# A change to a kernel

A Trainium2 kernel in raw Bass. Each change is traced through the code before it is run; then its result is given, and at the end why.

## The inputs

The reference program's inputs, by name, type and shape:

~~~text
L0_attn_x: float32 [2, 1024, 128]
L0_attn_W_qkv: float32 [384, 128]
L0_attn_W_out: float32 [128, 128]
L0_ffn_W1: float32 [8, 128, 512]
L0_ffn_b1: float32 [8, 512]
L0_ffn_W2: float32 [8, 512, 128]
L0_ffn_b2: float32 [8, 128]
L0_c: float32 [2, 128]
L0_wmod: float32 [128, 768]
~~~

## The kernel

This version passes the check below. Parts that the changes do not touch are left out, as marked.

~~~python
from contextlib import ExitStack
import concourse.bass as bass
from concourse import mybir
F32 = mybir.dt.float32
F16 = mybir.dt.float16
I32 = mybir.dt.int32
ALU = mybir.AluOpType
ACT = mybir.ActivationFunctionType
AX = mybir.AxisListType
P = 128
B, L, E = 2, 1024, 128
HEADS = 16
D = E // HEADS
CHUNK = 32
HALF = 4
HALVES = L // (P * HALF)
STEPS = B * HALVES
TILES = B * L // P
CPT = P // CHUNK
CPH = HALF * CPT
HG = P // CHUNK
GROUPS = HEADS // HG
GW = HG * D + HG
NUM = HG * D
OW = GROUPS * GW
EXPERTS = 8
FF = 512
FC = FF // P
SLOTS = TILES + EXPERTS - 1
PLACES = TILES
NO_PLACE = EXPERTS * PLACES
LN_EPS = 1e-5
SCALE = float(D) ** -0.5
RSQRT_SEED = float(0x5F3759DF)
W = HALF * P
SPREAD = 32.0
def build(nc, x_d, wqkv_d, wout_d, w1_d, b1_d, w2_d, b2_d, c_d, wmod_d, out_d):
    rows_d = nc.dram_tensor("rows_x1_h2", (B * L, 2 * E), F32, kind="Internal").ap()
    with ExitStack() as ctx:
        def sb(name, shape, dtype=F32):
            return ctx.enter_context(nc.sbuf_tensor(name, [P, *shape], dtype))
        def sem(name):
            return ctx.enter_context(nc.semaphore(name))
        ps = ctx.enter_context(nc.psum_tensor("ps", [P, 8, 512], F32))
# ... lines 45 to 58 left out
        row_mod = sb("row_mod", [B, 4, E])
        gates = sb("gates", [B, 2, E])
        row_cb1 = sb("row_cb1", [B, E])
        w1 = sb("w1", [EXPERTS + 1, FF])
        w2 = sb("w2", [EXPERTS + 1, FC, E])
        b1_rows = sb("b1_rows", [P])
        b1 = sb("b1", [(EXPERTS + 1) * FC])
        b2_pair = sb("b2_pair", [EXPERTS, E])
        ident = sb("ident", [P])
        before = sb("before", [P], F16)
# ... lines 69 to 80 left out
        den_mask = sb("den_mask", [HG])
        def two(name, shape, dtype=F32):
            return [sb(f"{name}{h}", shape, dtype) for h in range(2)]
        def one(name, shape, dtype=F32):
            return [sb(name, shape, dtype)] * 2
# ... lines 86 to 93 left out
        rs_b = sb("rs_b", [TILES])
        xn = two("xn", [HALF, E])
        part_a = sb("part_a", [5 * W + CPH * HG * CHUNK])
        h_t, e_q, e_k, k_t, e_kt_rows = [[part_a[:, k * W:(k + 1) * W]] * 2 for k in range(5)]
# ... lines 98 to 102 left out
        q_t = [arena[:, h * W:(h + 1) * W] for h in range(2)]
        q_hi = two("q_hi", [W], F16)
        q_lo = two("q_lo", [W], F16)
        k_hi = one("k_hi", [W], F16)
        k_lo = one("k_lo", [W], F16)
        kx_all = sb("kx_all", [2, 2, CPH, HG, CHUNK], F16)
        kx_hi = [kx_all[:, 0, h, :, :, :] for h in range(2)]
        kx_lo = [kx_all[:, 1, h, :, :, :] for h in range(2)]
        k_tok = two("k_tok", [HALF, P])
        v_tok = two("v_tok", [HALF, GROUPS, GW])
        vx = [arena[:, 2 * W + h * CPH * OW:2 * W + (h + 1) * CPH * OW]
              .rearrange("p (c g n) -> p c g n", c=CPH, g=GROUPS) for h in range(2)]
# ... lines 115 to 117 left out
        b2 = part[0][:, :, :, :].rearrange("p t c o -> p (t c o)")[:, 0:(EXPERTS + 1) * E] \
            .rearrange("p (e d) -> p e d", d=E)
        state = two("state", [HALF + 1, OW])
        den = two("den", [HEADS])
        rden = two("rden", [HEADS])
        heads_out = one("heads_out", [HALF, E])
        a_t = one("a_t", [W])
# ... lines 125 to 128 left out
        gate_sgn = a_t[0][:, :].rearrange("p (b k e) -> p b k e", b=B, k=2)
        rt_s = two("rt_s", [2 * HALF])
        rt_t = two("rt_t", [2 * HALF])
        rt_i = two("rt_i", [2 * HALF], I32)
        rt_f = two("rt_f", [2 * HALF])
        rt_m = two("rt_m", [2 * HALF])
        rt_g = sb("rt_g", [TILES])
        rt_r = two("rt_r", [2 * HALF])
        rt_k = two("rt_k", [2 * HALF])
        rt_i2 = sb("rt_i2", [2 * HALF], I32)
        rt_i3 = sb("rt_i3", [2 * HALF], I32)
        onehot = sb("onehot", [TILES, EXPERTS], F16)
        earlier = sb("earlier", [STEPS - 1, EXPERTS], F16)
        rank_sb = sb("rank_sb", [HALF, EXPERTS])
        rank8 = two("rank8", [2 * HALF, EXPERTS])
        oh_place = two("oh_place", [2 * HALF, P], F16)
        oh_token = two("oh_token", [2 * HALF, P], F16)
        table = sb("table", [P])
        table16 = sb("table16", [P], F16)
        total = sb("total", [EXPERTS])
        tot_i = sb("tot_i", [EXPERTS], I32)
        tiles_of = sb("tiles_of", [EXPERTS])
        ends = two("ends", [EXPERTS])
        passed = sb("passed", [SLOTS, EXPERTS])
        weighed = sb("weighed", [SLOTS, EXPERTS])
        slot_g = sb("slot_g", [SLOTS])
        slot_b = sb("slot_b", [SLOTS])
        slot_c = sb("slot_c", [SLOTS])
        slot_gi = sb("slot_gi", [SLOTS], I32)
        slot_gm = sb("slot_gm", [SLOTS], I32)
        pick = sb("pick", [SLOTS], F16)
        tok_f = sb("tok_f", [SLOTS])
        tok_e = sb("tok_e", [SLOTS])
        src_f = sb("src_f", [SLOTS])
        src_i = sb("src_i", [SLOTS], I32)
        dst_f = sb("dst_f", [SLOTS])
        dst_i = sb("dst_i", [SLOTS], I32)
        second = sb("second", [SLOTS])
        first = sb("first", [SLOTS])
        got = arena[:, :].rearrange("p (n a e) -> p n a e", n=SLOTS, a=2)
        h_row = two("h_row", [E])
        h_hi = two("h_hi", [P], F16)
        h_lo = two("h_lo", [P], F16)
        w1_now = [flat[:, k * 2 * FF:(k + 1) * 2 * FF].bitcast(F16).rearrange("p (x a f) -> p x a f", x=2, a=2)
                  for k in range(2)]
        hid = [part[0][:, :, :, :].rearrange("p t c o -> p (t c o)")[:, k * 2 * FF:(k + 1) * 2 * FF]
               .rearrange("p (x c t) -> p x c t", x=2, c=FC) for k in range(2)]
        b2_now = kx_all[:, :, :, :, :, :].rearrange("p a h c k m -> p (a h c k m)").bitcast(F32)[:, 0:SLOTS * E] \
            .rearrange("p (n e) -> p n e", n=SLOTS)
        b1_now = sb("b1_now", [SLOTS, 2 * FC])
        y_b = sb("y_b", [E])
        gate_a = sb("gate_a", [E])
        gate_b = sb("gate_b", [E])
        y_g = sb("y_g", [E])
        done = got[:, :, 0, :]
        in_small = sem("in_small")
        in_x0 = sem("in_x0")
        in_x = sem("in_x")
        in_w1 = sem("in_w1")
        in_w2 = sem("in_w2")
        in_b2 = sem("in_b2")
        const = sem("const")
        masks = sem("masks")
        setup_pe = sem("setup_pe")
        setup_act = sem("setup_act")
        setup_dve = sem("setup_dve")
        dve_cols = sem("dve_cols")
        dve_gates = sem("dve_gates")
        dve_stats = sem("dve_stats")
        b2_ready = sem("b2_ready")
        dve_xn = sem("dve_xn")
        pool_xn = sem("pool_xn")
        pe_xT = sem("pe_xT")
        pe_q = sem("pe_q")
        pe_k = sem("pe_k")
        pe_vT = sem("pe_vT")
        pe_kv = sem("pe_kv")
        pe_vx = sem("pe_vx")
        pe_qk = sem("pe_qk")
        pe_ds = sem("pe_ds")
        pe_o = sem("pe_o")
# ... lines 210 to 231 left out
        dve_sm = sem("dve_sm")
        dve_st = sem("dve_st")
        dve_ao = sem("dve_ao")
        dve_x1 = sem("dve_x1")
        dve_h2 = sem("dve_h2")
        dve_perm = sem("dve_perm")
        pool_oh = sem("pool_oh")
        pool_v = sem("pool_v")
        dve_oh = sem("dve_oh")
        dve_v = sem("dve_v")
        dve_run = sem("dve_run")
        pe_total = sem("pe_total")
        dve_pick = sem("dve_pick")
        pe_slots = sem("pe_slots")
        dve_slots = sem("dve_slots")
        rows_out = sem("rows_out")
        gathered_even = sem("gathered_even")
        gathered_odd = sem("gathered_odd")
        gathered = (gathered_even, gathered_odd)
        act_row = sem("act_row")
        pe_hT = sem("pe_hT")
        act_hT = sem("act_hT")
        act_w1hi = sem("act_w1hi")
        pool_w1lo = sem("pool_w1lo")
        act_bias = sem("act_bias")
        dve_w1 = sem("dve_w1")
        dve_hlo = sem("dve_hlo")
        pe_w1 = sem("pe_w1")
        act_hid = sem("act_hid")
        dve_hid = sem("dve_hid")
        pe_y2 = sem("pe_y2")
        y_free = sem("y_free")
        dve_done = sem("dve_done")
        scattered = sem("scattered")
        turns = sem("turns")
        def wait_alone(eng, semaphore, value):
            eng.wait_ge(semaphore, value)
            eng.sem_inc(turns, 1)
        TURNS = range(-1, STEPS + 1)
        def parts_of(u):
            return u + 1 < STEPS, 0 <= u < STEPS, u > 0
        def banks_of(s):
            return (3, 2, 0, 1, 5) if s == 0 else (3, 2, 3, 2, 3)
        block = ctx.enter_context(nc.Block())
        @block.sync
        def _(sp):
            with nc.allow_non_contiguous_dma(reason="rows of experts"):
                sp.dma_start(x_all[:, 0:HALF, :], x_d[0:W, :].rearrange("(t p) e -> p t e", p=P)).then_inc(in_x0, 16)
                sp.dma_start(c_rows[0:B, :], c_d).then_inc(in_small, 16)
                sp.dma_start(wqkv[:, :, :], wqkv_d.rearrange("(g o) e -> o g e", o=P)).then_inc(in_small, 16)
                sp.dma_start(wmod[:, :], wmod_d).then_inc(in_small, 16)
                sp.dma_start(wout[:, :], wout_d).then_inc(in_small, 16)
                sp.dma_start(b1_rows[0:EXPERTS * FC, :], b1_d.rearrange("e (c p) -> (e c) p", p=P)).then_inc(in_small, 16)
                sp.dma_start(x_all[:, HALF:, :], x_d[W:, :].rearrange("(t p) e -> p t e", p=P)).then_inc(in_x, 16)
                sp.dma_start(b2[:, 0:EXPERTS, :], b2_d.rearrange("e d -> (e d)").partition_broadcast(P)
                             .rearrange("p (e d) -> p e d", d=E)).then_inc(in_b2, 16)
                sp.dma_start(b2[:, EXPERTS, :], b2_d[0, :].partition_broadcast(P)).then_inc(in_b2, 16)
                w1_v = w1_d.rearrange("e d f -> d e f")
                w2_v = w2_d.rearrange("e (c p) d -> p e c d", p=P)
                for e in range(EXPERTS):
                    sp.dma_start(w1[:, e, :], w1_v[:, e, :]).then_inc(in_w1, 16)
                    sp.dma_start(w2[:, e, :, :], w2_v[:, e, :, :]).then_inc(in_w2, 16)
                sp.dma_start(w1[:, EXPERTS, :], w1_v[:, 0, :]).then_inc(in_w1, 16)
                sp.dma_start(w2[:, EXPERTS, :, :], w2_v[:, 0, :, :]).then_inc(in_w2, 16)
                for s in range(STEPS):
                    sp.wait_ge(dve_h2, s + 1)
                    if s:
                        sp.wait_ge(rows_out, 16 * s)
                    sp.dma_start(rows_d[s * W:(s + 1) * W, :].rearrange("(t p) c -> p t c", p=P),
                                 rows[s % 2][:, :, :, :].rearrange("p t a e -> p t (a e)")).then_inc(rows_out, 16)
                sp.wait_ge(rows_out, 16 * STEPS)
        @block.gpsimd
        def _(pool):
# ... lines 305 to 332 left out
            def floor(y, f, i, m):
                g.tensor_copy(i, y)
                pool.drain()
                g.tensor_copy(f, i)
                pool.drain()
                g.tensor_tensor(m, f, y, ALU.subtract)
                pool.drain()
                g.tensor_scalar(m, m, 0.0, None, ALU.is_gt)
                pool.drain()
                g.tensor_tensor(f, f, m, ALU.subtract)
                pool.drain()
            def rest(x, f, divisor, out, m):
                g.tensor_scalar(m, f, -float(divisor), None, ALU.mult)
                pool.drain()
                g.tensor_tensor(out, x, m, ALU.add)
                pool.drain()
            def expert_of(c):
# ... lines 350 to 370 left out
                for j in range(HALF):
                    last = g.tensor_tensor(earlier[:, c + 1, :], earlier[:, c if j == 0 else c + 1, :],
                                           onehot[:, c * HALF + j, :], ALU.add)
                    if j < HALF - 1:
# ... lines 375 to 400 left out
            def norm_x(s):
                if s >= 2:
                    pool.wait_ge(pe_xT, s - 1)
                for j in range(HALF):
                    t = s * HALF + j
                    last = g.tensor_scalar(xn[s % 2][:, j, :], x_all[:, t, :], mean_var[:, t, 0:1], rstd[:, t:t + 1],
                                           ALU.subtract, ALU.mult)
                last.then_inc(pool_xn, 1)
# ... lines 409 to 428 left out
            def gather(n):
                if n >= 2:
                    pool.wait_ge(gathered[n % 2], 16 * (n // 2))
                g.indirect_dma_start(out=got[:, n, :, :].rearrange("p a e -> p (a e)"), out_offset=None,
                                     in_=rows_d, in_offset=bass.IndirectOffsetOnAxis(ap=src_i[:, n:n + 1], axis=0)
                                     ).then_inc(gathered[n % 2], 16)
            ahead = 4
            for n in range(ahead):
                gather(n)
            for n in range(SLOTS):
                if n + ahead < SLOTS:
                    gather(n + ahead)
                pool.wait_ge(dve_done, n + 1)
                g.indirect_dma_start(out=out_d, out_offset=bass.IndirectOffsetOnAxis(ap=dst_i[:, n:n + 1], axis=0),
                                     in_=done[:, n, :], in_offset=None, bounds_check=B * L - 1, oob_is_err=False
                                     ).then_inc(scattered, 16)
            pool.wait_ge(scattered, 16 * SLOTS)
        @block.scalar
        def _(act):
            a = nc.scalar
            act.wait_ge(setup_pe, 1)
            a.activation(silu_tmp[:, :], ps[:, 0, 0:B], ACT.Exp, scale=-1.0)
            a.activation(c_t[:, :], ps[:, 0, 0:B], ACT.Copy).then_inc(setup_act, 1)
            a.activation(w_t[:, :], ps[:, 1, 0:3 * E], ACT.Copy)
            a.activation(wo_t[:, :], ps[:, 2, 0:E], ACT.Copy)
            a.activation(b1[:, 0:EXPERTS * FC], ps[:, 3, 0:EXPERTS * FC], ACT.Copy, scale=SPREAD ** 2)
            a.activation(b1[:, EXPERTS * FC:], ps[:, 3, 0:FC], ACT.Copy, scale=SPREAD ** 2).then_inc(setup_act, 1)
            act.wait_ge(dve_cols, 1)
            def spread_values(s, f):
                act.wait_ge(pe_vx, s * CPT + f + 1)
                a.activation(vx[s % 2][:, 4 * f:4 * f + 4, :, 0:NUM].rearrange("p c g n -> p (c g) n"),
                             ps[:, 2 + f % 2, :].rearrange("p (c n) -> p c n", n=NUM), ACT.Copy).then_inc(act_vx, 1)
            def high_parts(s):
                act.wait_ge(dve_q, s + 1)
                a.activation(q_hi[s % 2][:, :], q_t[s % 2][:, :], ACT.Copy, scale=SPREAD).then_inc(act_qhi, 1)
                act.wait_ge(dve_k, s + 1)
                a.activation(k_hi[s % 2][:, :], k_t[s % 2][:, :], ACT.Copy, scale=SPREAD).then_inc(act_khi, 1)
            for u in TURNS:
                has_a, has_b, has_c = parts_of(u)
                s, h, b = u + 1, (u + 1) % 2, (u + 1) // HALVES
                c = u - 1
                if has_c and has_b:
                    act.wait_ge(pe_aT, c + 1)
                    if c == 0:
                        act.wait_ge(dve_gates, 1)
                    a.activation(a_t[0][:, :], ps[:, 6, :], ACT.Copy).then_inc(act_aT, 1)
                elif has_c:
                    for n in range(2):
                        act.wait_ge(pe_aT, c + 1 + n)
                        a.activation(a_t[0][:, n * 2 * P:(n + 1) * 2 * P], ps[:, 2 - 2 * n, 0:2 * P],
                                     ACT.Copy).then_inc(act_aT, 1)
                if has_a:
                    act.wait_ge(pe_xT, s + 1)
                    bank_q, bank_k, bank_v, *bank_kv = banks_of(s)
                    a.activation(h_t[h][:, :], ps[:, 2, :], ACT.Identity, scale=col_ca1[:, b:b + 1],
                                 bias=col_sa[:, b:b + 1]).then_inc(act_h, 1)
                    act.wait_ge(pe_q, s + 1)
                    if s:
                        act.wait_ge(dve_q, s)
                    a.activation(e_q[h][:, :], ps[:, bank_q, :], ACT.Exp)
                    a.activation(q_t[h][:, :], ps[:, bank_q, :], ACT.Relu).then_inc(act_eq, 1)
                    act.wait_ge(pe_k, s + 1)
                    if s:
                        act.wait_ge(dve_klo, s)
                    a.activation(e_k[h][:, :], ps[:, bank_k, :], ACT.Exp)
                    a.activation(k_t[h][:, :], ps[:, bank_k, :], ACT.Relu).then_inc(act_ek, 1)
                    if s == 0:
                        high_parts(s)
                    act.wait_ge(pe_vT, s + 1)
                    if s == 0:
                        act.wait_ge(masks, 1)
                    else:
                        act.wait_ge(pe_vx, s * CPT)
                    for k in range(HG):
                        last = a.activation(vx_t[h][:, :, k, :], ps[:, bank_v, :].rearrange("p (c m) -> p c m", m=CHUNK),
                                            ACT.Copy, scale=head_mask[:, k:k + 1])
                    last.then_inc(act_vTx, 1)
                    if s:
                        high_parts(s)
                    for n in range(2):
# ... lines 509 to 513 left out
                        a.activation(e_kt[h][:, two_tiles, :], kv[:, :, 0:P], ACT.Exp)
                        a.activation(k_tok[h][:, two_tiles, :], kv[:, :, 0:P], ACT.Relu)
                        for t in range(2):
                            last = a.activation(v_tok[h][:, 2 * n + t, :, 0:NUM],
                                                kv[:, t, P:].rearrange("p (g c) -> p g c", g=GROUPS), ACT.Copy)
                        last.then_inc(act_vt, 1)
                if u == 3:
                    act.wait_ge(in_w1, 16 * (EXPERTS + 1))
                    act.wait_ge(dve_kt, 2 * STEPS)
                    a.activation(w1_parts[:, :, 0, :], w1[:, :, :], ACT.Copy, scale=SPREAD).then_inc(act_w1hi, 1)
                if u >= 2 and u - 2 < STEPS - 2:
                    act.wait_ge(pe_rank, u - 1)
                    if u > 2:
                        act.wait_ge(pool_v, u - 2)
                    a.activation(rank_sb[:, :, :].rearrange("p t e -> p (t e)"), ps[:, 6, 0:HALF * EXPERTS],
                                 ACT.Copy).then_inc(act_rank, 1)
                if has_a:
                    spread_values(s, 0)
                    spread_values(s, 1)
                    if s:
                        act.wait_ge(dve_klo, s + 1)
                        for k in range(HG):
                            last = a.activation(kx_lo[h][:, :, k, :],
                                                k_lo[h][:, :].rearrange("p (c m) -> p c m", m=CHUNK),
                                                ACT.Copy, scale=head_mask[:, k:k + 1])
                        last.then_inc(act_kx, 1)
                    spread_values(s, 2)
                    spread_values(s, 3)
            def stage_biases(n):
                expert = act.value_load(slot_gm[0:1, bass.ds(n, 1)], min_val=0, max_val=EXPERTS - 1)
                a.activation(b1_now[:, bass.ds(n, 1), :].rearrange("p a c -> p (a c)"),
                             b1[:, bass.ds(expert * FC, 2 * FC)], ACT.Copy)
                a.activation(b2_now[:, bass.ds(n, 1), :].rearrange("p a e -> p (a e)"),
                             b2_pair[:, bass.ds(expert, 1), :].rearrange("p a e -> p (a e)"), ACT.Copy).then_inc(act_bias, 1)
            def row(n, k):
                a.activation(h_row[k][:, :], got[:, bass.ds(n, 1), 1, :].rearrange("p a e -> p (a e)"),
                             ACT.Copy).then_inc(act_row, 1)
            def column(k):
                a.activation(h_hi[k][:, :], ps[:, 6 + k, 0:P], ACT.Copy, scale=SPREAD).then_inc(act_hT, 1)
            def relu_first(n, k):
                for c in range(FC):
                    last = a.activation(hid[k][:, 0, c, :], ps[:, 2 * k, c * P:(c + 1) * P], ACT.Relu,
                                        bias=b1_now[:, bass.ds(n, 1), c])
                last.then_inc(act_hid, 1)
            act.wait_ge(dve_slots, 1)
            act.wait_ge(b2_ready, 1)
            stage_biases(0)
            for n in range(2):
                act.wait_ge(gathered[n], 16)
                row(n, n)
                act.wait_ge(pe_hT, n + 1)
                column(n)
            stage_biases(1)
            act.drain()
            with act.Fori(0, SLOTS // 2 - 1) as i:
                for k in range(2):
                    n = i * 2 + k
                    wait_alone(act, gathered[k], i * 16 + 32)
                    row(n + 2, k)
                    wait_alone(act, pe_w1, n * 2 + 1)
                    relu_first(n, k)
                    stage_biases(n + 2)
                    wait_alone(act, pe_hT, n + 3)
                    wait_alone(act, pe_w1, n * 2 + 2)
                    column(k)
            for n in range(SLOTS - SLOTS % 2 - 2, SLOTS):
                k = n % 2
                if n + 2 < SLOTS:
                    act.wait_ge(gathered[k], 16 * (n // 2 + 2))
                    row(n + 2, k)
                act.wait_ge(pe_w1, 2 * n + 1)
                relu_first(n, k)
                if n + 2 < SLOTS:
                    stage_biases(n + 2)
                    act.wait_ge(pe_hT, n + 3)
                    act.wait_ge(pe_w1, 2 * n + 2)
                    column(k)
        @block.vector
        def _(dve):
            v = nc.vector
            order = dve.drain
            def statistics(src, stats_of, means):
                for j, x in enumerate(src):
                    v.bn_stats(out=stats_of[:, j, :], in_=x)
                order()
                for j in range(len(src)):
                    v.bn_aggr(out=means[:, j, :], in_=stats_of[:, j, :])
                order()
            def root_seed(means, r, x):
                v.tensor_scalar(x, means[:, :, 1], LN_EPS, None, ALU.add)
                order()
                v.tensor_scalar(r.bitcast(I32), x.bitcast(I32), -0.5, RSQRT_SEED, ALU.mult, ALU.add)
                order()
            def root_steps(r, x, steps):
                ra, rb = rs_a[:, 0:x.shape[1]], rs_b[:, 0:x.shape[1]]
                for _ in range(steps):
                    v.scalar_tensor_tensor(ra, r, -0.5, x, ALU.mult, ALU.mult)
                    order()
                    v.tensor_tensor(rb, ra, r, ALU.mult)
                    order()
                    v.scalar_tensor_tensor(r, rb, 1.5, r, ALU.add, ALU.mult)
                    order()
            dve.wait_ge(in_x0, 16)
            statistics([x_all[:, j, :] for j in range(HALF)], stats, mean_var)
            root_seed(mean_var[:, 0:HALF, :], rstd[:, 0:HALF], var[:, 0:HALF])
            root_steps(rstd[:, 0:HALF], var[:, 0:HALF], 3)
            dve.wait_ge(setup_act, 1)
# ... lines 621 to 655 left out
            def make_gates():
# ... lines 657 to 668 left out
                order()
                v.tensor_tensor(gates[:, :, :, :], gate_abs[:, :, :, :], gate_sgn[:, :, :, :], ALU.mult)
                order()
                v.tensor_scalar(gates[:, :, 1, :], gates[:, :, 1, :], 0.5, None, ALU.mult)
                dve.wait_ge(setup_act, 2)
                v.tensor_tensor(wo_g[:, :, :], gates[:, :, 0, :], wo_t[:, :].unsqueeze(1).broadcast_to([P, B, E]),
                                ALU.mult).then_inc(dve_gates, 1)
            def mask_attention(s, r):
                dve.wait_ge(pe_qk, GROUPS * s + r + 1)
                if s and r == 0:
                    dve.wait_ge(pe_o, HALF * s)
                v.tensor_tensor(attn[s % 2][:, r, :, :], ps[:, r % 2, :].rearrange("p (c l) -> p c l", l=CHUNK),
                                causal[:, :].unsqueeze(1).broadcast_to([P, CPH, CHUNK]),
                                ALU.mult).then_inc(dve_at, 1)
            def mask_sums(s, j):
                h = s % 2
                dve.wait_ge(pe_ds, HALF * s + j + 1)
                v.tensor_tensor(part[h][:, j, :, :].rearrange("p (a c) o -> p a c o", a=2),
                                ps[:, 4:6, 0:2 * OW].rearrange("p a (c o) -> p a c o", c=2),
                                state_mask[:, :].unsqueeze(1).unsqueeze(1).broadcast_to([P, 2, 2, OW]),
                                ALU.mult).then_inc(dve_sm, 1)
                order()
                before_tile = state[h][:, j, :] if (j or s % HALVES == 0) else state[1 - h][:, HALF, :]
                v.tensor_tensor(state[h][:, j + 1, :], before_tile, part[h][:, j, CPT - 1, :],
                                ALU.add).then_inc(dve_st, 1)
# ... lines 694 to 706 left out
            def scale_x1(c):
                for j in range(HALF):
                    v.scalar_tensor_tensor(xn2[:, j, :], rows[c % 2][:, j, 0, :], mean_var2[:, j, 0:1],
                                           row_cb1[:, c // HALVES, :], ALU.subtract, ALU.mult)
            def make_h2(c):
                for j in range(HALF):
                    last = v.scalar_tensor_tensor(rows[c % 2][:, j, 1, :], xn2[:, j, :], rstd2[:, j:j + 1],
                                                  row_mod[:, c // HALVES, 1, :], ALU.mult, ALU.add)
                last.then_inc(dve_h2, 1)
            for u in TURNS:
# ... lines 717 to 727 left out
                if has_c:
# ... lines 729 to 732 left out
                    if has_b:
                        v.tensor_tensor(rows[hc][:, :, 0, :], ps[:, 7, :].rearrange("p (t e) -> p t e", e=E),
                                        x_all[:, c * HALF:(c + 1) * HALF, :], ALU.add).then_inc(dve_x1, 1)
                    else:
                        for n in range(2):
                            dve.wait_ge(pe_y, c + 1 + n)
# ... lines 739 to 743 left out
                if has_b:
                    mask_attention(u, 1)
                if has_c and not late:
                    root_seed(mean_var2[:, :, :], rstd2[:, :], var[:, 0:HALF])
                    root_steps(rstd2[:, :], var[:, 0:HALF], 1)
                if has_b:
                    mask_sums(u, 1)
                    order()
                if has_c and not late:
                    root_steps(rstd2[:, :], var[:, 0:HALF], 2)
                if has_b:
# ... lines 755 to 758 left out
                if has_a:
# ... lines 760 to 763 left out
                    v.scalar_tensor_tensor(k_t[h][:, :], e_k[h][:, :], 1.0, k_t[h][:, :], ALU.min,
                                           ALU.add).then_inc(dve_k, 1)
                if has_c and not late:
                    scale_x1(c)
                if has_b:
                    mask_sums(u, 2)
                if has_b:
                    mask_attention(u, 3)
                if has_c and not late:
                    if not has_b:
                        order()
# ... lines 775 to 889 left out
            v.tensor_tensor(slot_c[:, :], iota_row[:, 0:SLOTS], slot_b[:, :], ALU.subtract)
            v.tensor_scalar(slot_gm[:, :], slot_gi[:, :], EXPERTS - 1, None, ALU.bitwise_and)
            dve.wait_ge(pe_perm, STEPS - 1)
            v.tensor_tensor(table16[:, :], table[:, :], ps[:, 4, 0:P], ALU.add)
            order()
            v.scalar_tensor_tensor(slot_c[:, :], slot_g[:, :], float(PLACES), slot_c[:, :], ALU.mult, ALU.add)
            order()
            v.tensor_scalar(pick[:, :], slot_c[:, :], part_f[:, 0:1], None, ALU.is_equal).then_inc(dve_pick, 1)
            dve.wait_ge(pe_slots, 1)
            v.tensor_copy(tok_f[:, :], ps[:, 2, 0:SLOTS])
            order()
            v.tensor_scalar(tok_e[:, :], tok_f[:, :], 0.5, part_far[:, 0:1], ALU.is_lt, ALU.mult)
            v.tensor_scalar(src_f[:, :], tok_f[:, :], -1.0, 0.0, ALU.add, ALU.max)
            v.tensor_scalar(second[:, :], tok_f[:, :], L + 0.5, None, ALU.is_gt)
            v.tensor_scalar(first[:, :], tok_f[:, :], L + 0.5, None, ALU.is_lt)
            order()
            v.tensor_copy(src_i[:, :], src_f[:, :])
            v.tensor_tensor(dst_f[:, :], tok_e[:, :], src_f[:, :], ALU.add)
            order()
            v.tensor_copy(dst_i[:, :], dst_f[:, :]).then_inc(dve_slots, 1)
            order()
            v.memset(den[0][:, :], 0.0).then_inc(y_free, 2)
            def stage_w1(n, k):
                expert = dve.value_load(slot_gm[0:1, bass.ds(n, 1)], min_val=0, max_val=EXPERTS - 1)
                v.tensor_copy(w1_now[k][:, :, :, :], w1_parts[:, bass.ds(expert, 2), :, :]).then_inc(dve_w1, 1)
            def low_part(n, k):
                dve.wait_ge(act_hT, n + 1)
                v.scalar_tensor_tensor(h_lo[k][:, :], ps[:, 6 + k, 0:P], SPREAD, h_hi[k][:, :], ALU.mult,
                                       ALU.subtract).then_inc(dve_hlo, 1)
            def relu_second(n, k):
                dve.wait_ge(act_bias, n + 1)
                dve.wait_ge(pe_w1, n * 2 + 2)
                for c in range(FC):
                    last = v.tensor_scalar(hid[k][:, 1, c, :], ps[:, 2 * k + 1, c * P:(c + 1) * P],
                                           b1_now[:, bass.ds(n, 1), FC + c], 0.0, ALU.add, ALU.max)
                last.then_inc(dve_hid, 1)
            def gate_of(n):
                v.tensor_scalar(gate_a[:, :], gates[:, 1, 1, :], second[:, bass.ds(n, 1)], None, ALU.mult)
                order()
                v.scalar_tensor_tensor(gate_b[:, :], gates[:, 0, 1, :], first[:, bass.ds(n, 1)], gate_a[:, :],
                                       ALU.mult, ALU.add)
            def finish(n, k):
                dve.wait_ge(pe_y2, n + 1)
                v.scalar_tensor_tensor(y_b[:, :], ps[:, 4 + k, 0:E], 1.0 / SPREAD ** 2,
                                       b2_now[:, bass.ds(n, 1), :].rearrange("p a e -> p (a e)"),
                                       ALU.mult, ALU.add).then_inc(y_free, 1)
                order()
                v.tensor_tensor(y_g[:, :], y_b[:, :], gate_b[:, :], ALU.mult)
                order()
                x1 = got[:, bass.ds(n, 1), 0, :].rearrange("p a e -> p (a e)")
                v.tensor_tensor(x1, y_g[:, :], x1, ALU.add).then_inc(dve_done, 1)
            def slot(n, k):
                stage_w1(n + 2, k)
                gate_of(n)
                low_part(n + 2, k)
                relu_second(n + 1, 1 - k)
                finish(n, k)
            dve.wait_ge(pool_w1lo, 1)
            dve.wait_ge(pe_y, STEPS + 1)
            for n in range(2):
                stage_w1(n, n)
                low_part(n, n)
            relu_second(0, 0)
            with dve.Fori(0, SLOTS // 2 - 1) as i:
                slot(i * 2, 0)
                slot(i * 2 + 1, 1)
            for n in range(SLOTS - SLOTS % 2 - 2, SLOTS - 1):
                if n + 2 < SLOTS:
                    slot(n, n % 2)
                else:
                    gate_of(n)
                    relu_second(n + 1, (n + 1) % 2)
                    finish(n, n % 2)
            gate_of(SLOTS - 1)
            finish(SLOTS - 1, 0)
        @block.tensor
        def _(pe):
            def mm(out, lhsT, rhs, start=True, stop=True, **k):
                return nc.tensor.matmul(out, lhsT, rhs, start=start, stop=stop, **k)
            def tr(out, src, n=P):
                return nc.tensor.transpose(out, src, ident[0:n, 0:n])
            pe.wait_ge(const, 1)
            pe.wait_ge(in_small, 80)
            tr(ps[:, 0, 0:B], c_rows[0:B, :], B)
            for k in range(3):
                tr(ps[:, 1, k * P:(k + 1) * P], wqkv[:, k, :])
            tr(ps[:, 2, 0:P], wout[:, :])
            tr(ps[:, 3, 0:EXPERTS * FC], b1_rows[0:EXPERTS * FC, :], EXPERTS * FC).then_inc(setup_pe, 1)
            def chunk_attention(s, r):
                h, i = s % 2, GROUPS * s + r
                if r == 0:
                    pe.wait_ge(dve_qlo, s + 1)
                    pe.wait_ge(dve_kx, s + 1)
                    if s:
                        pe.wait_ge(act_kx, s)
                if i >= 2:
                    pe.wait_ge(dve_at, i - 1)
                rp = slice(r * CHUNK, (r + 1) * CHUNK)
                for c in range(CPH):
                    o = ps[:, r % 2, c * CHUNK:(c + 1) * CHUNK]
                    cs = slice(c * CHUNK, (c + 1) * CHUNK)
                    hi = kx_hi[h][rp, c, :, :].rearrange("p k m -> p (k m)")
                    lo = kx_lo[h][rp, c, :, :].rearrange("p k m -> p (k m)")
                    mm(o, hi, q_hi[h][rp, cs], stop=False)
# ... lines 994 to 996 left out
            def chunk_sums(s, j):
                h = s % 2
                if j == 0:
                    pe.wait_ge(dve_kt, 2 * s + 2)
                if HALF * s + j:
                    pe.wait_ge(dve_sm, HALF * s + j)
                for c in range(CPT):
                    n = (c + 1) * CHUNK
                    last = mm(ps[:, 4 + c // 2, (c % 2) * OW:(c % 2 + 1) * OW], k_tok[h][0:n, j, :],
                              v_tok[h][0:n, j, :, :].rearrange("p g c -> p (g c)"))
                last.then_inc(pe_ds, 1)
            def outputs(s, j):
# ... lines 1009 to 1015 left out
                elif j == 0:
                    if s == 0:
                        pe.wait_ge(dve_gates, 1)
                    elif s >= 2:
                        pe.wait_ge(act_rank, s - 1)
                    else:
                        pe.wait_ge(act_aT, s)
                elif s >= 3:
                    pe.wait_ge(dve_perm, s - 2)
                elif s:
                    pe.wait_ge(dve_x1, s)
                at_start = state[h][:, j, :] if (j or s % HALVES == 0) else state[1 - h][:, HALF, :]
                mm(ps[:, bank, 0:OW], q_t[h][:, j * P:(j + 1) * P], at_start, stop=False, skip_group_check=True)
                for c in range(1, CPT):
# ... lines 1030 to 1037 left out
                last.then_inc(pe_o, 1)
            def ranks(bank, first, n, c):
                out = ps[:, bank, 0:n * EXPERTS].rearrange("p (t e) -> p t e", e=EXPERTS)
                mm(out, before[:, :], onehot[:, first:first + n, :], stop=False, skip_group_check=True)
                for j in range(n - 1):
                    mm(out[:, j + 1:, :], ones[:, :],
                       onehot[:, first + j:first + j + 1, :].broadcast_to([P, n - 1 - j, EXPERTS]),
                       start=False, skip_group_check=True)
                mm(out, ones[:, :], earlier[:, c:c + 1, :].broadcast_to([P, n, EXPERTS]),
                   start=False, skip_group_check=True).then_inc(pe_rank, 1)
            def places(bank, k, n):
                for j in range(n):
                    last = mm(ps[:, bank, 0:P], oh_token[k][:, j, :], oh_place[k][:, j, :], start=(j == 0),
                              stop=(j == n - 1))
                last.then_inc(pe_perm, 1)
            def outputs_transposed(s, j):
                pe.wait_ge(dve_ao, HALF * s + j + 1)
                t = tr(ps[:, 2 - 2 * (j // 2), (j % 2) * P:(j % 2 + 1) * P], heads_out[s % 2][:, j, :])
                if j % 2:
                    t.then_inc(pe_aT, 1)
            def spread(s, f):
                if s == 0 and f < 2:
                    pe.wait_ge(act_vTx, 1)
                elif f < 2:
                    pe.wait_ge(act_vt, 2 * s + f + 1)
                else:
                    pe.wait_ge(act_vx, s * CPT + f - 1)
                for i in range(4):
                    last = tr(ps[:, 2 + f % 2, i * P:(i + 1) * P], vx_t[s % 2][:, 4 * f + i, :, :].rearrange("p k m -> p (k m)"))
                last.then_inc(pe_vx, 1)
            def by_token(s, n):
                for t in range(2):
                    j = 2 * n + t
                    last = mm(ps[:, banks_of(s)[3 + n], t * 256:t * 256 + 256], h_t[s % 2][:, j * P:(j + 1) * P], w_t[:, E:])
                last.then_inc(pe_kv, 1)
            for u in TURNS:
# ... lines 1074 to 1080 left out
                if u == 0:
                    spread(0, 2)
                    spread(0, 3)
                if has_c and has_b:
                    pe.wait_ge(dve_ao, HALF * (c + 1))
                    for j in range(HALF):
# ... lines 1087 to 1090 left out
                if has_c:
                    for j in range(HALF):
                        if has_b:
                            bank, place, count = 7, j, 1
                        else:
                            bank, place, count = 3 - 2 * (j // 2), j % 2, 1 + j // 2
                        pe.wait_ge(act_aT, c + count)
                        last = mm(ps[:, bank, place * P:(place + 1) * P], a_t[0][:, j * P:(j + 1) * P],
                                  wo_g[:, c // HALVES, :])
                        if j == HALF - 1 or not has_b and j == 1:
                            last.then_inc(pe_y, 1)
                if u < 0:
# ... lines 1103 to 1106 left out
                if has_a:
                    if s == 0:
                        pe.wait_ge(setup_act, 2)
                        pe.wait_ge(dve_xn, 1)
                    else:
                        pe.wait_ge(pool_xn, s)
                        pe.wait_ge(act_vx, CPT * s - 1)
# ... lines 1114 to 1152 left out
                if u == 3:
                    pe.wait_ge(pool_v, 1)
                    pe.wait_ge(dve_x1, u)
                    places(7, 0, HALF)
                if u >= 2 and u - 2 < STEPS - 2:
                    pe.wait_ge(pool_oh, u - 1)
                    ranks(6, (u - 2) * HALF, HALF, u - 2)
# ... lines 1160 to 1162 left out
                if has_b:
                    for j in range(HALF):
                        outputs(u, j)
                        if has_a and j < 2:
                            spread(s, 2 + j)
                        if u == STEPS - 1 and j >= 1:
                            outputs_transposed(u, j - 1)
                if u == STEPS - 1:
# ... lines 1171 to 1178 left out
            last.then_inc(pe_total, 1)
            pe.wait_ge(dve_v, 1)
            places(4, 1, 2 * HALF)
            pe.wait_ge(dve_pick, 1)
            mm(ps[:, 2, 0:SLOTS], table16[:, :], pick[:, :]).then_inc(pe_slots, 1)
            def row_transposed(k):
                tr(ps[:, 6 + k, 0:P], h_row[k][:, :]).then_inc(pe_hT, 1)
            def hidden(k):
                for x in range(2):
                    for c in range(FC):
                        o, cs = ps[:, 2 * k + x, c * P:(c + 1) * P], slice(c * P, (c + 1) * P)
                        mm(o, w1_now[k][:, x, 0, cs], h_hi[k][:, :], stop=False)
                        mm(o, w1_now[k][:, x, 0, cs], h_lo[k][:, :], start=False, stop=False)
                        last = mm(o, w1_now[k][:, x, 1, cs], h_hi[k][:, :], start=False)
                    last.then_inc(pe_w1, 1)
            def second_layer(k, x, expert):
                for c in range(FC):
                    last = mm(ps[:, 4 + k, 0:E], hid[k][:, x, c, :],
                              w2[:, bass.ds(expert + x, 1), c, :].rearrange("p a e -> p (a e)"),
                              start=(x == 0 and c == 0), stop=(x == 1 and c == FC - 1))
                return last
            pe.wait_ge(in_w2, 16 * (EXPERTS + 1))
            pe.wait_ge(dve_slots, 1)
            for k in range(2):
                pe.wait_ge(act_row, k + 1)
                row_transposed(k)
            pe.wait_ge(dve_w1, 1)
            pe.wait_ge(dve_hlo, 1)
            hidden(0)
            def slot(n, k):
                expert = pe.value_load(slot_gm[0:1, bass.ds(n, 1)], min_val=0, max_val=EXPERTS - 1)
                pe.wait_ge(act_row, n + 3)
                row_transposed(k)
                pe.wait_ge(dve_w1, n + 2)
                pe.wait_ge(dve_hlo, n + 2)
                hidden(1 - k)
                pe.wait_ge(y_free, n + 1)
                pe.wait_ge(act_hid, n + 1)
                second_layer(k, 0, expert)
                pe.wait_ge(dve_hid, n + 1)
                second_layer(k, 1, expert).then_inc(pe_y2, 1)
            with pe.Fori(0, SLOTS // 2 - 1) as i:
                slot(i * 2, 0)
                slot(i * 2 + 1, 1)
            for n in range(SLOTS - SLOTS % 2 - 2, SLOTS):
                k = n % 2
                expert = pe.value_load(slot_gm[0:1, n:n + 1], min_val=0, max_val=EXPERTS - 1)
                if n + 2 < SLOTS:
                    pe.wait_ge(act_row, n + 3)
                    row_transposed(k)
                if n + 1 < SLOTS:
                    pe.wait_ge(dve_w1, n + 2)
                    pe.wait_ge(dve_hlo, n + 2)
                    hidden(1 - k)
                pe.wait_ge(y_free, n + 1)
                pe.wait_ge(act_hid, n + 1)
                second_layer(k, 0, expert)
                pe.wait_ge(dve_hid, n + 1)
                second_layer(k, 1, expert).then_inc(pe_y2, 1)
_INS = ["L0_attn_x", "L0_attn_W_qkv", "L0_attn_W_out", "L0_ffn_W1", "L0_ffn_b1", "L0_ffn_W2", "L0_ffn_b2",
        "L0_c", "L0_wmod"]
def kernel(**inputs):
    import numpy as np
    import concourse.bacc as bacc
    from concourse.bass_utils import run_bass_kernel_spmd
    nc = bacc.Bacc("TRN2", target_bir_lowering=False, num_devices=1)
    arrays, aps = {}, []
    for name in _INS:
        a = np.ascontiguousarray(inputs[name])
        if name == "L0_attn_x":
            a = a.reshape(B * L, E)
        arrays[f"in_{name}"] = a
        aps.append(nc.dram_tensor(f"in_{name}", a.shape, mybir.dt.from_np(a.dtype), kind="ExternalInput").ap())
    out = nc.dram_tensor("out_rows", (B * L, E), F32, kind="ExternalOutput").ap()
    build(nc, *aps, out)
    r = run_bass_kernel_spmd(nc, [arrays], core_ids=[0])
    return r.results[0]["out_rows"].reshape(B, L, E)
~~~

## The check

Each version is built for the chip and then run in the instruction-level simulator with its race detector on. The run must end, and the outputs must be finite and agree with the reference within bounds. A version can fail by a data race, a semaphore race, a deadlock, NaN or inf, wrong values, a read of memory that it has not written, or a refusal by the build. The simulator fills memory that was never written with NaN and refuses most reads of bytes that still belong to an earlier tile. The race detector takes semaphore waits and drains, with what follows from them, as order. Queue order serves between TensorE's matmuls and transposes, except in the row-tile case below; on another engine it does not order a compute instruction's write after an earlier compute instruction's read, whatever the distance. It also counts as data races, when nothing orders them, two engines on one PSUM bank and 32-partition quadrant, reads included; two matmuls from different row tiles of one tiling mode into one bank and quadrant; and two Pool instructions in which different Q7 cores both read or both write the same 16 partitions, the cores being counted from each operand's start partition. A wait on an engine's compute instruction covers its earlier compute instructions. Most reads of SBUF or PSUM bytes last written under another tensor's name are refused, padding included.

## Change 1, to the kernel above

~~~diff
--- before.py
+++ after.py
@@ -177,7 +177,7 @@
             .rearrange("p (n e) -> p n e", n=SLOTS)
         b1_now = sb("b1_now", [SLOTS, 2 * FC])
         y_b = sb("y_b", [E])
-        gate_a = sb("gate_a", [E])
+        gate_a = two("gate_a", [E])
         gate_b = sb("gate_b", [E])
         y_g = sb("y_g", [E])
         done = got[:, :, 0, :]
@@ -258,7 +258,9 @@
         dve_hlo = sem("dve_hlo")
         pe_w1 = sem("pe_w1")
         act_hid = sem("act_hid")
+        act_hid2 = sem("act_hid2")
         dve_hid = sem("dve_hid")
+        act_gate = sem("act_gate")
         pe_y2 = sem("pe_y2")
         y_free = sem("y_free")
         dve_done = sem("dve_done")
@@ -555,6 +557,14 @@
                     last = a.activation(hid[k][:, 0, c, :], ps[:, 2 * k, c * P:(c + 1) * P], ACT.Relu,
                                         bias=b1_now[:, bass.ds(n, 1), c])
                 last.then_inc(act_hid, 1)
+            def relu_second(n):
+                for c in range(FC):
+                    last = a.activation(hid[0][:, 1, c, :], ps[:, 1, c * P:(c + 1) * P], ACT.Relu,
+                                        bias=b1_now[:, bass.ds(n, 1), FC + c])
+                last.then_inc(act_hid2, 1)
+            def gate_second(n, k):
+                a.activation(gate_a[k][:, :], gates[:, 1, 1, :], ACT.Copy, scale=second[:, bass.ds(n, 1)]
+                             ).then_inc(act_gate, 1)
             act.wait_ge(dve_slots, 1)
             act.wait_ge(b2_ready, 1)
             stage_biases(0)
@@ -573,9 +583,12 @@
                     wait_alone(act, pe_w1, n * 2 + 1)
                     relu_first(n, k)
                     stage_biases(n + 2)
+                    wait_alone(act, pe_w1, n * 2 + 2)
+                    if k == 0:
+                        relu_second(n)
                     wait_alone(act, pe_hT, n + 3)
-                    wait_alone(act, pe_w1, n * 2 + 2)
                     column(k)
+                    gate_second(n, k)
             for n in range(SLOTS - SLOTS % 2 - 2, SLOTS):
                 k = n % 2
                 if n + 2 < SLOTS:
@@ -583,11 +596,14 @@
                     row(n + 2, k)
                 act.wait_ge(pe_w1, 2 * n + 1)
                 relu_first(n, k)
+                act.wait_ge(pe_w1, 2 * n + 2)
+                if k == 0:
+                    relu_second(n)
                 if n + 2 < SLOTS:
                     stage_biases(n + 2)
                     act.wait_ge(pe_hT, n + 3)
-                    act.wait_ge(pe_w1, 2 * n + 2)
                     column(k)
+                gate_second(n, k)
         @block.vector
         def _(dve):
             v = nc.vector
@@ -916,19 +932,17 @@
                 dve.wait_ge(act_hT, n + 1)
                 v.scalar_tensor_tensor(h_lo[k][:, :], ps[:, 6 + k, 0:P], SPREAD, h_hi[k][:, :], ALU.mult,
                                        ALU.subtract).then_inc(dve_hlo, 1)
-            def relu_second(n, k):
+            def relu_second(n):
                 dve.wait_ge(act_bias, n + 1)
                 dve.wait_ge(pe_w1, n * 2 + 2)
                 for c in range(FC):
-                    last = v.tensor_scalar(hid[k][:, 1, c, :], ps[:, 2 * k + 1, c * P:(c + 1) * P],
+                    last = v.tensor_scalar(hid[1][:, 1, c, :], ps[:, 3, c * P:(c + 1) * P],
                                            b1_now[:, bass.ds(n, 1), FC + c], 0.0, ALU.add, ALU.max)
                 last.then_inc(dve_hid, 1)
-            def gate_of(n):
-                v.tensor_scalar(gate_a[:, :], gates[:, 1, 1, :], second[:, bass.ds(n, 1)], None, ALU.mult)
-                order()
-                v.scalar_tensor_tensor(gate_b[:, :], gates[:, 0, 1, :], first[:, bass.ds(n, 1)], gate_a[:, :],
+            def finish(n, k):
+                dve.wait_ge(act_gate, n + 1)
+                v.scalar_tensor_tensor(gate_b[:, :], gates[:, 0, 1, :], first[:, bass.ds(n, 1)], gate_a[k][:, :],
                                        ALU.mult, ALU.add)
-            def finish(n, k):
                 dve.wait_ge(pe_y2, n + 1)
                 v.scalar_tensor_tensor(y_b[:, :], ps[:, 4 + k, 0:E], 1.0 / SPREAD ** 2,
                                        b2_now[:, bass.ds(n, 1), :].rearrange("p a e -> p (a e)"),
@@ -939,29 +953,28 @@
                 x1 = got[:, bass.ds(n, 1), 0, :].rearrange("p a e -> p (a e)")
                 v.tensor_tensor(x1, y_g[:, :], x1, ALU.add).then_inc(dve_done, 1)
             def slot(n, k):
+                dve.wait_ge(pe_w1, n * 2 + 2)
                 stage_w1(n + 2, k)
-                gate_of(n)
                 low_part(n + 2, k)
-                relu_second(n + 1, 1 - k)
+                if k == 0:
+                    relu_second(n + 1)
                 finish(n, k)
             dve.wait_ge(pool_w1lo, 1)
             dve.wait_ge(pe_y, STEPS + 1)
             for n in range(2):
                 stage_w1(n, n)
                 low_part(n, n)
-            relu_second(0, 0)
             with dve.Fori(0, SLOTS // 2 - 1) as i:
                 slot(i * 2, 0)
                 slot(i * 2 + 1, 1)
-            for n in range(SLOTS - SLOTS % 2 - 2, SLOTS - 1):
+            for n in range(SLOTS - SLOTS % 2 - 2, SLOTS):
+                k = n % 2
                 if n + 2 < SLOTS:
-                    slot(n, n % 2)
+                    slot(n, k)
                 else:
-                    gate_of(n)
-                    relu_second(n + 1, (n + 1) % 2)
-                    finish(n, n % 2)
-            gate_of(SLOTS - 1)
-            finish(SLOTS - 1, 0)
+                    if k == 0 and n + 1 < SLOTS:
+                        relu_second(n + 1)
+                    finish(n, k)
         @block.tensor
         def _(pe):
             def mm(out, lhsT, rhs, start=True, stop=True, **k):
@@ -1205,7 +1218,7 @@
             pe.wait_ge(dve_w1, 1)
             pe.wait_ge(dve_hlo, 1)
             hidden(0)
-            def slot(n, k):
+            def slot(n, k, pair):
                 expert = pe.value_load(slot_gm[0:1, bass.ds(n, 1)], min_val=0, max_val=EXPERTS - 1)
                 pe.wait_ge(act_row, n + 3)
                 row_transposed(k)
@@ -1215,11 +1228,11 @@
                 pe.wait_ge(y_free, n + 1)
                 pe.wait_ge(act_hid, n + 1)
                 second_layer(k, 0, expert)
-                pe.wait_ge(dve_hid, n + 1)
+                pe.wait_ge(dve_hid if k else act_hid2, pair + 1)
                 second_layer(k, 1, expert).then_inc(pe_y2, 1)
             with pe.Fori(0, SLOTS // 2 - 1) as i:
-                slot(i * 2, 0)
-                slot(i * 2 + 1, 1)
+                slot(i * 2, 0, i)
+                slot(i * 2 + 1, 1, i)
             for n in range(SLOTS - SLOTS % 2 - 2, SLOTS):
                 k = n % 2
                 expert = pe.value_load(slot_gm[0:1, n:n + 1], min_val=0, max_val=EXPERTS - 1)
@@ -1233,7 +1246,7 @@
                 pe.wait_ge(y_free, n + 1)
                 pe.wait_ge(act_hid, n + 1)
                 second_layer(k, 0, expert)
-                pe.wait_ge(dve_hid, n + 1)
+                pe.wait_ge(dve_hid if k else act_hid2, n // 2 + 1)
                 second_layer(k, 1, expert).then_inc(pe_y2, 1)
 _INS = ["L0_attn_x", "L0_attn_W_qkv", "L0_attn_W_out", "L0_ffn_W1", "L0_ffn_b1", "L0_ffn_W2", "L0_ffn_b2",
         "L0_c", "L0_wmod"]
~~~

### Trace

1. The diff, hunk by hunk.
 - `gate_a` becomes two SBUF buffers of [P, E].
 - Semaphores `act_hid2` and `act_gate` are new.
 - ACT gains `relu_second(n)` (bank 1 to `hid[0][:, 1]`) and `gate_second(n, k)` (`gates`, `second` to `gate_a[k]`).
 - The ACT loop and tail move `pe_w1` 2n+2 ahead of `pe_hT` n+3, run `relu_second` for k = 0, and end each slot with `gate_second`.
 - DVE `relu_second` keeps only bank 3 and `hid[1]`. `gate_of` goes, and `finish` waits for `act_gate` and forms `gate_b`.
 - DVE `slot` starts with a wait on `pe_w1` 2n+2. The call `relu_second(0, 0)` goes, and the tail is recast.
 - PE waits on `dve_hid if k else act_hid2`, with `pair + 1` or `n // 2 + 1`.

2. Counts. SLOTS = 16 + 8 - 1 = 23; the Fori loops make 10 trips, n = 0..19, and the tail takes 20, 21, 22. `act_hid2` is raised for n = 0, 2, ..., 22, which is 12 times; PE at n = 22 asks for 22 // 2 + 1 = 12. `dve_hid` is raised for odd n by `relu_second(n + 1)` in even DVE slots 0..20, 11 times; PE at n = 21 asks for 11. `act_gate` is raised once per slot, 23 times, and `finish(22)` asks for 23. In the middle, n = 10 gives pair 5 and a wait for 6, and `relu_second` has run on 0, 2, 4, 6, 8, 10. The counts agree.

3. Can the new waits form a cycle? `finish(n)` needs `gate_second(n)`, which needs `pe_w1` 2n+2 and, while `n + 2 < SLOTS`, `pe_hT` n+3. The latter opens PE slot n, after PE slot n-1, whose `y_free` wait is n. With 2 given at the start, this needs finishes up to n-3. PE `hidden(n+1)` needs `dve_hlo` n+2, from DVE slot n-1. DVE slot 0 waits for `pe_w1` 2, given by `hidden(0)` before the loop. `relu_second(1)` on DVE needs `pe_w1` 4, from `hidden(1)` in PE slot 0, which needs only `dve_hlo` 2. Each wait points backwards, so no cycle is found.

4. Operands. `gate_second` reads SBUF and writes SBUF with a [P, 1] scale. The Trainium skill's ScalarE page allows per-partition pointer scale operands, and the `ACT.Copy` calls with `head_mask` have this form. `gates` and `second` are written by DVE before the increment of `dve_slots`, which ACT awaits. Bank 1 is read by ACT as fp32, which is legal. SBUF growth is 512 bytes a partition.

5. Who now orders the removed DVE waits? `b2_now[n]` in `finish(n)` used to follow `act_bias`; `gate_second(n)` comes after `stage_biases(n)` on ACT, so `act_gate` n+1 covers it. `relu_second(n)` on ACT reads `b1_now[n]`, staged in trip n-2 ahead of `column`, whose `act_hT` n+1 feeds `low_part(n)`, `dve_hlo` n+1 and then `hidden(n)`. The ACT wait on `pe_w1` therefore covers it; slots 0 and 1 are likewise staged ahead of `act_hT` 1 or the drain. `w1_now[k]` and `h_lo[k]` are overwritten for n+2 after the new DVE wait on `pe_w1` 2n+2, so `hidden(n)` has finished reading.

6. Bank 1 and `hid[0]`: can PE overwrite bank 1 while ACT reads it? `hidden(n+2)` is in PE slot n+1, after `second_layer(n, x=1)`, which waited for `act_hid2`. `hid[0][:, 1]` is rewritten by ACT for n+2 after `pe_w1` 2n+6, from a matmul issued after the second layer of n. The Trainium skill states that matmuls complete in program order, so this closes. Bank 3 with `hid[1]` mirrors it through `dve_hid`.

7. `gate_b`, `y_b`, `y_g` on DVE: `gate_b` is read by the `y_g` instruction, followed by `order()`, before the next `finish` writes it; write to read is separated by the `order()` after `y_b`. This closes.

8. `gate_a[k]`: is ACT's write for slot n ordered after DVE's read for slot n-2? Take n = 2, k = 0. The reader is `finish(0, 0)`: `v.scalar_tensor_tensor(gate_b[:, :], ..., gate_a[k][:, :], ...)`. DVE slot 0 runs `stage_w1(2)`, `low_part(2)` (`dve_hlo` to 3), `relu_second(1)` (`dve_hid` to 1), then this read. The first increments after it are `y_free` to 3 and `dve_done` to 1.
 ACT before `gate_second(2, 0)` has waited for `gathered[0]` 48 in total across gathers 0, 2, 4 (i = 1: 16 + 32), `pe_w1` 5 and 6, and `pe_hT` 5.
 - `gathered[0]` 48 is gather(4), issued in Pool trip 0 ahead of its `dve_done` 1 wait. It carries nothing from `finish(0)`.
 - `pe_w1` 6 is `hidden(2)` in PE slot 1, which needs `dve_w1` 3 and `dve_hlo` 3, both raised before the read.
 - `pe_hT` 5 opens PE slot 2, after slot 1, which waited for `y_free` 2 (all from the initial memset) and `dve_hid` 1, again before the read. The `y_free` 3 wait comes later in slot 2, after the transpose has been issued.
 So no wait reaches back to the read.

9. Could an odd slot or a later trip differ? For n = 11: `pe_hT` 14 follows PE slot 10, with `y_free` 11, covering finishes up to 8. `gathered[1]` at i = 5 is gather(13), issued after `dve_done` 9, again `finish(8)`. `dve_hlo` 12 is `low_part(11)`, ahead of `finish(9)` in DVE slot 9. The read at `finish(9)` stays uncovered. Two buffers give a distance of two slots, while the chains reach three slots back. At n = 22 in the tail there is only `pe_w1` 46 from `hidden(22)`, needing `dve_hlo` 23 from DVE slot 20, before the read in `finish(20)`.

10. Does the earlier `act_gate` wait help? It orders write n-2 before the read, not the read before write n. The two ACT writes themselves are ordered by `act_row` through PE to `pe_hT`. The removed `gate_of` kept `gate_a` on one engine, with drains; the move to ACT took that order away.

11. Weighing: counts, values, bank use and progress hold. The fault found is the write-after-read on `gate_a[k]` between ACT and DVE, present from n = 2 on every schedule as an absent order, even if the timing usually keeps the data right. A detector that takes only waits and drains as order is expected to report it as a data race.

Verdict before the run: it fails with a data race (chance of passing: 5 in 100).

### Result

The version failed with a data race.

~~~text
RaceCondition: Single-core race (core 0)
WRITE(gate_a0) without proper synchronization with prior op READ(gate_a0) which is DVE instruction #412, but this WRITE is only synchronized with DVE instructions through #411.
Prior Instruction I-1838 : DVE TensorScalarPtr out=[dt.float32@gate_b_set:[[128, 128], [1, 128]]] in=[dt.float32@gates_set+128:[[512, 128], [1, 128]], dt.float32@first_set:R[DVE_tmp_1841][[23, 128], [1, 1]], dt.float32@gate_a0_set:[[128, 128], [1, 128]]] op0=AluOpType.mult reverse0=False op1=AluOpType.add reverse1=False apply_transpose=False is_tensor_scalar_addr=False is_scalar_tensor_tensor=True is_tensor_tensor_scan=False negate_second_output=False 
Current Instruction I-893 : ACT Activation out=[dt.float32@gate_a0_set:[[128, 128], [1, 128]]] in=[dt.float32@gates_set+384:[[512, 128], [1, 128]], 0, dt.float32@second_set:R[Activation_tmp_891][[23, 128], [1, 1]], 0] func=ActivationFunctionType.Copy  update:S[act_gate]++1
~~~

## Trying a fix

Steps 8 and 9 found this: ACT I-893 rewrites `gate_a0` ordered only through DVE #411, while `finish` reads it in #412 (I-1838). ACT needs a finish-side count; `y_free` at `n + 1` covers finishes through n-2, and inside `gate_second` serves loop and tail.

~~~diff
--- before.py
+++ after.py
@@ -564,4 +564,5 @@
                 last.then_inc(act_hid2, 1)
             def gate_second(n, k):
+                wait_alone(act, y_free, n + 1)
                 a.activation(gate_a[k][:, :], gates[:, 1, 1, :], ACT.Copy, scale=second[:, bass.ds(n, 1)]
                              ).then_inc(act_gate, 1)
~~~

`y_free` starts at 2, so a wait for n + 1 includes `finish(n - 2)`, whose increment follows its `gate_a` read on DVE. Slots 0 and 1 pass on the memset; n = 22 needs 23, reached at `finish(20)`. The new wait needs only `pe_y2` and `act_gate` of n-2, so no cycle arises. The remaining risk is a second fault behind the first, likely in the tail, where ACT has fewer links through PE than in the loop. Chance of passing: 89 in 100.

The patched version passed the check.

The run confirms that the `y_free` wait closes the reuse and that no other fault shows; the patched version was not run on a chip. The patch cures the fault, giving up ACT running more than two slots ahead of `finish`. In the forecast, "needs only `pe_y2` and `act_gate` of n-2" is false: on DVE, waits on `pe_w1`, `act_hT` and, for even n, `act_bias` stand before that `finish`. All are given earlier.

## Why change 1 failed

The rule that decides comes from the check: between engines only waits and drains, with what follows from them, are order, so a buffer that one engine rewrites needs a wait that reaches past the other engine's last read. Before the change, DVE both wrote and read `gate_a`, with `order()` drains between.

The Trainium skill calls unsynchronized access by independent engines a real hazard. Whether ACT would overtake this short window on a chip is unclear.

The trace in hindsight. The trace's verdict was right, and by the real cause: step 8 decided it, and step 9's distances recount correctly.

Step 10 goes too far in "The two ACT writes themselves are ordered by `act_row` through PE to `pe_hT`": for n = 22 that path is missing, since after `gate_second(20)` no `row` or `pe_hT` wait follows (`n + 2 < SLOTS` fails for 21 and 22), and `pe_w1` 46 reaches no further on DVE than `dve_hlo` 23, raised before `finish(20)`. The repair's `y_free` 23 orders that pair too, through `finish(20)` and `act_gate` 21.

Step 3 is too narrow in "which needs only `dve_hlo` 2": `hidden(1)` in PE slot 0 also stands behind the waits for `act_row` 3 and `dve_w1` 2, though both are given without it and no cycle follows.

The patched version's pass settles the counts, the question of a cycle and bank 1 for the checker. The call of `make_gates`, on which step 4 counts for `gates`, is in left-out lines; the steps that decided the verdict rest on printed ones.

To carry over. When a scratch write moves to another engine and gets two buffers, follow each wait before the write back to the last reader's instruction two slots earlier; if every one of them ends short of it, even by one instruction, the reuse is unordered.
